# A change to a kernel

A Trainium2 kernel in Tile for eight cores. Each change is traced through the code before it is run; then its result is given, and at the end why.

## The inputs

From the reference program:

~~~python
kernel_name = 'mk_conv_preact_d2_conv_nchw64_r2_425499'
~~~

The reference program's inputs, by name, type and shape, before any split over the cores:

~~~text
x: bfloat16 [16, 32, 128, 128]
L0_conv_att_w1: bfloat16 [17, 32]
L0_conv_bn_gamma: bfloat16 [17]
L0_conv_bn_beta: bfloat16 [17]
L0_conv_att_w2: bfloat16 [4, 17]
L0_conv_weight: bfloat16 [4, 32, 1, 3, 3]
L0_conv_conv1_w: bfloat16 [32, 32]
L0_conv_conv1_b: bfloat16 [32]
L1_conv_w_hidden: bfloat16 [192, 32]
L1_conv_w_dw: bfloat16 [192, 1, 3, 3]
L1_conv_norm_w: bfloat16 [64]
L1_conv_norm_b: bfloat16 [64]
L1_conv_w_out: bfloat16 [32, 64]
~~~

## The kernel

This version passes the check below.

~~~python
import numpy as np
import ml_dtypes
import concourse.bass as bass
import concourse.tile as tile
from concourse import mybir
from concourse.libnrt import (
    PhysicalAddress,
    get_dma_mask_from_physical,
    logical_to_physical_core_id,
)
F32 = mybir.dt.float32
BF16 = mybir.dt.bfloat16
AF = mybir.ActivationFunctionType
ALU = mybir.AluOpType
AX = mybir.AxisListType
GN_EPS = 1e-5
LN_EPS = 1e-5
BN_EPS = 1e-5
def input_shard_spec():
    return {"x": (("core_a", "core_b", "hbm"), None, None, None)}
def _dft_tables():
    py, px = np.meshgrid(np.arange(8), np.arange(8), indexing="ij")
    aq, ak, ci = [], [], []
    done = set()
    for ky in range(8):
        for kx in range(8):
            if (ky, kx) in done:
                continue
            done.add((ky, kx))
            done.add(((-ky) % 8, (-kx) % 8))
            th = 2 * np.pi * (ky * py + kx * px) / 8
            re, im = np.cos(th).ravel(), -np.sin(th).ravel()
            if ky % 4 == 0 and kx % 4 == 0:
                aq.append(re)
                ak.append(re)
                ci.append(re / 64)
                continue
            aq += [re, im, re, im]
            ak += [re, im, im, re]
            ci += [2 * re / 64, -2 * re / 64, 2 * im / 64, 2 * im / 64]
    pad = 128 - len(aq)
    z = [np.zeros(64)] * pad
    return np.array(aq + z), np.array(ak + z), np.array(ci + z)
def _constants():
    aq, ak, ci = _dft_tables()
    fq = np.concatenate([aq.T, aq.T], 0)
    fk = np.concatenate([ak.T, ak.T], 0)
    blk = np.kron(np.eye(2), np.ones((64, 64)))
    cent = np.eye(128) - blk / 64
    ones = np.kron(np.eye(2), np.ones((64, 32))) / 64
    bf = np.concatenate([fq, fk, ci, cent, ones, np.eye(128)], 1)
    sel = np.kron(np.ones((4, 4)), np.eye(32)) / 4
    f32 = np.concatenate([sel, np.eye(128)], 1)
    return bf.astype(ml_dtypes.bfloat16), f32.astype(np.float32)
def kernel(tc, ins, outs):
    nc = tc.nc
    out = outs[0]
    x = ins["x"]
    cbf_np, cf_np = _constants()
    cbf_d = nc.inline_tensor(cbf_np, name="dft_consts")
    cf_d = nc.inline_tensor(cf_np, name="sel_consts")
    import contextlib
    with contextlib.ExitStack() as es:
        E = es.enter_context
        const = E(tc.tile_pool(name="const", bufs=1))
        big = E(tc.tile_pool(name="big", bufs=2))
        mid = E(tc.tile_pool(name="mid", bufs=2))
        work = E(tc.tile_pool(name="work", bufs=3))
        small = E(tc.tile_pool(name="small", bufs=2))
        psum = E(tc.tile_pool(name="ps", bufs=1, space=bass.MemoryType.PSUM))
        dram = E(tc.tile_pool(name="dram", bufs=1, space=bass.MemoryType.DRAM))
        turn = [0]
        def ps(bank=None):
            if bank is None:
                bank = turn[0]
                turn[0] = (bank + 1) % 8
            return psum.tile([128, 512], F32, name=f"ps{bank}", tag=f"ps{bank}")
        gath = dram.tile([16, 32, 128, 128], BF16, name="gath")
        x4 = [mid.tile([128, 4, 10, 128], BF16, name="x4", tag="x4") for _ in range(2)]
        cbf = const.tile([128, cbf_np.shape[1]], BF16, name="cbf")
        cf = const.tile([128, 256], F32, name="cf")
        XS, XR, XW = 32 * 128 * 128, 128, 128
        xa = x[:, :, :, :]
        def load_x4(b):
            t = x4[b]
            def rows(s, g, n, r, k):
                off = xa.offset + b * XS + (s * 32 + g * 8 - 1 + r) * XR
                return bass.AP(xa.tensor, off, [[8 * XR, n], [128 * XR, 32], [1, k * XW]])
            for s in (1, 2):
                nc.sync.dma_start(t[:, s].rearrange("p r w -> p (r w)"), rows(s, 0, 4, 0, 10))
            nc.sync.dma_start(t[32:128, 0].rearrange("p r w -> p (r w)"), rows(0, 1, 3, 0, 10))
            nc.sync.dma_start(t[0:32, 0, 1:10].rearrange("p r w -> p (r w)"), rows(0, 0, 1, 1, 9))
            nc.sync.dma_start(t[0:96, 3].rearrange("p r w -> p (r w)"), rows(3, 0, 3, 0, 10))
            nc.sync.dma_start(t[96:128, 3, 0:9].rearrange("p r w -> p (r w)"), rows(3, 3, 1, 0, 9))
        eps = const.tile([128, 1], F32, name="eps")
        nc.vector.memset(eps[:], GN_EPS)
        for t in x4:
            nc.vector.memset(t[0:32, 0, 0, :], 0.0)
            nc.vector.memset(t[96:128, 3, 9, :], 0.0)
        load_x4(0)
        aw1_b = const.tile([32, 17], BF16, name="aw1_b")
        nc.scalar.dma_start(cf[:], cf_d[:, :])
        nc.scalar.dma_start(aw1_b[:], ins["L0_conv_att_w1"].rearrange("h c -> c h"))
        nc.scalar.preload_act_table_set("natural_log_exp_and_others")
        wk_b = const.tile([32, 37], BF16, name="wk_b")
        c1_b = const.tile([32, 32], BF16, name="c1_b")
        aw2_b = const.tile([17, 6], BF16, name="aw2_b")
        def col(name):
            return ins[name].rearrange("(h a) -> h a", a=1)
        nc.gpsimd.dma_start(c1_b[:], ins["L0_conv_conv1_w"][:, :])
        nc.gpsimd.dma_start(
            wk_b[:, 0:36].rearrange("c (k t) -> c k t", k=4),
            ins["L0_conv_weight"].rearrange("k c a i j -> c k (a i j)"),
        )
        nc.gpsimd.dma_start(wk_b[:, 36:37], col("L0_conv_conv1_b"))
        nc.gpsimd.dma_start(aw2_b[:, 0:4], ins["L0_conv_att_w2"].rearrange("k h -> h k"))
        nc.gpsimd.dma_start(aw2_b[:, 4:5], col("L0_conv_bn_gamma"))
        nc.gpsimd.dma_start(aw2_b[:, 5:6], col("L0_conv_bn_beta"))
        load_x4(1)
        nc.sync.dma_start(cbf[:], cbf_d[:, :])
        wh = const.tile([96, 2, 32], BF16, name="wh")
        wd = const.tile([96, 2, 9], BF16, name="wd")
        wo_b = const.tile([32, 64], BF16, name="wo_b")
        nwb_b = const.tile([64, 2], BF16, name="nwb_b")
        nc.gpsimd.dma_start(wh[:], ins["L1_conv_w_hidden"].rearrange("(h o) c -> o h c", h=2))
        nc.gpsimd.dma_start(
            wd[:], ins["L1_conv_w_dw"].rearrange("(h o) a i j -> o h (a i j)", h=2)
        )
        nc.gpsimd.dma_start(wo_b[:], ins["L1_conv_w_out"][:, :])
        nc.gpsimd.dma_start(nwb_b[:, 0:1], col("L1_conv_norm_w"))
        nc.gpsimd.dma_start(nwb_b[:, 1:2], col("L1_conv_norm_b"))
        fq, fk = cbf[:, 0:128], cbf[:, 128:256]
        ci = cbf[:, 256:320]
        cent = cbf[:, 320:448]
        ones = cbf[:, 448:512]
        identb = cbf[:, 512:640]
        sel, ident = cf[:, 0:128], cf[:, 128:256]
        def f32_of(t, name):
            f = const.tile(list(t.shape), F32, name=name)
            nc.scalar.copy(f[:], t[:])
            return f
        def l0_params():
            c1r = const.tile([32, 4, 32], F32, name="c1r")
            nc.scalar.copy(c1r[:], c1_b[:].unsqueeze(1).to_broadcast([32, 4, 32]))
            p = ps(4)
            nc.tensor.matmul(
                p[:, 0:32], c1r[:].rearrange("o g c -> o (g c)"), ident[0:32, 0:32], start=True, stop=True
            )
            c1T = const.tile([128, 32], F32, name="c1T")
            nc.scalar.copy(c1T[:], p[:, 0:32])
            wkf = f32_of(wk_b, "wkf")
            p = ps(5)
            nc.tensor.matmul(p[:, 0:37], sel[0:32, :], wkf[:], start=True, stop=True)
            wk = const.tile([128, 37], F32, name="wk")
            nc.scalar.activation(wk[:], p[:, 0:37], AF.Copy, scale=4.0)
            aw1 = f32_of(aw1_b, "aw1")
            aw2 = const.tile([17, 6], F32, name="aw2")
            nc.scalar.activation(aw2[:, 0:4], aw2_b[:, 0:4], AF.Copy, scale=1.0 / 30.0)
            nc.scalar.activation(aw2[:, 4:5], aw2_b[:, 4:5], AF.Copy, scale=float(1.0 / np.sqrt(1.0 + BN_EPS)))
            nc.scalar.copy(aw2[:, 5:6], aw2_b[:, 5:6])
            return c1T, wk, aw1, aw2
        def l1_params():
            whs = const.tile([96, 2, 9, 32], BF16, name="whs")
            for h in range(2):
                nc.gpsimd.tensor_tensor(
                    whs[:, h],
                    wh[:, h, :].unsqueeze(1).to_broadcast([96, 9, 32]),
                    wd[:, h, :].unsqueeze(2).to_broadcast([96, 9, 32]),
                    op=ALU.mult,
                )
            w1 = const.tile([96, 3, 192], BF16, name="w1")
            for h in range(2):
                p = ps(4 + h)
                for dy in range(3):
                    nc.tensor.matmul(
                        p[0:96, dy * 96 : dy * 96 + 96],
                        whs[:, h, dy * 3 : dy * 3 + 3, :].rearrange("o j c -> o (j c)"),
                        identb[0:96, 0:96],
                        start=True,
                        stop=True,
                    )
                nc.scalar.copy(
                    w1[:, :, h * 96 : h * 96 + 96],
                    p[0:96, 0:288].rearrange("p (d o) -> p d o", d=3),
                )
            p = ps(6)
            for h in range(2):
                O = slice(h * 64, h * 64 + 64)
                nc.tensor.matmul(p[O, 0:32], wo_b[:], identb[0:32, 0:32], start=True, stop=True,
                                 tile_position=(0, h * 64), skip_group_check=True)
                nc.tensor.matmul(p[O, 32:34], identb[0:64, 0:64], nwb_b[:], start=True, stop=True,
                                 tile_position=(0, h * 64), skip_group_check=True)
            nwr = const.tile([128, 34], F32, name="nwr")
            nc.scalar.copy(nwr[:], p[:, 0:34])
            wn = const.tile([128, 64], BF16, name="wn")
            wb = const.tile([128, 64], BF16, name="wb")
            for i, t in enumerate((wn, wb)):
                nc.gpsimd.memset(t[:], 0.0)
                for h in range(2):
                    P = slice(h * 64, h * 64 + 64)
                    nc.scalar.activation(
                        t[P, h * 32 : h * 32 + 32], nwr[P, 0:32], AF.Copy, scale=nwr[P, 32 + i : 33 + i]
                    )
            return w1, wn, wb
        def gn_scalars(stats, tag, bias=None, bank=None):
            mv = small.tile([128, 2], F32, name="mv", tag=tag + "mv")
            nc.vector.bn_aggr(mv[:], stats[:])
            if bias is not None:
                nc.vector.tensor_tensor(mv[:, 0:1], mv[:, 0:1], bias, op=ALU.add)
            nc.vector.scalar_tensor_tensor(
                mv[:, 1:2], mv[:, 0:1], mv[:, 0:1], mv[:, 1:2], op0=ALU.mult, op1=ALU.add
            )
            p = ps(bank)
            nc.tensor.matmul(p[:, 0:2], sel, mv[:], start=True, stop=True)
            yield
            me = small.tile([128, 2], F32, name="me", tag=tag + "me")
            nc.vector.tensor_copy(me[:], p[:, 0:2])
            var = small.tile([128, 2], F32, name="var", tag=tag + "var")
            nc.vector.scalar_tensor_tensor(
                var[:, 0:1], me[:, 0:1], me[:, 0:1], me[:, 1:2], op0=ALU.mult, op1=ALU.subtract
            )
            r = small.tile([128, 2], F32, name="rn", tag=tag + "rn")
            nc.scalar.activation(var[:, 1:2], var[:, 0:1], AF.Ln, scale=-1.0, bias=eps[:])
            nc.scalar.activation(r[:, 0:1], var[:, 1:2], AF.Exp, scale=-0.5)
            yield
            nc.vector.scalar_tensor_tensor(
                r[:, 1:2], me[:, 0:1], -1.0, r[:, 0:1], op0=ALU.mult, op1=ALU.mult
            )
            return me, r
        def l0_stats(b):
            st = small.tile([128, 8, 6], F32, name="st0", tag="st0")
            def chunk(i):
                s, g = (1, 2, 0, 3)[i // 2], i % 2
                nc.vector.bn_stats(
                    st[:, i, :],
                    x4[b][:, s, 1 + 4 * g : 5 + 4 * g, :].rearrange("p r w -> p (r w)"),
                )
            return st, chunk
        def l0_xn():
            xn = mid.tile([128, 4, 10, 130], BF16, name="xn", tag="xn", bufs=2)
            nc.gpsimd.memset(xn[:, :, :, 0:1], 0.0)
            nc.gpsimd.memset(xn[:, :, :, 129:130], 0.0)
            return xn
        def l0_norm(b, xn, r, s, eng):
            eng.tensor_scalar(
                xn[:, s, :, 1:129], x4[b][:, s], r[:, 0:1], r[:, 1:2], op0=ALU.mult, op1=ALU.add
            )
            if s == 0:
                eng.memset(xn[0:32, 0, 0, :], 0.0)
            elif s == 3:
                eng.memset(xn[96:128, 3, 9, :], 0.0)
        def l0_weights(me, r, bank):
            pooled = small.tile([128, 1], F32, name="pooled", tag="pooled")
            nc.vector.scalar_tensor_tensor(
                pooled[:], me[:, 0:1], r[:, 0:1], r[:, 1:2], op0=ALU.mult, op1=ALU.add
            )
            p = ps(bank)
            nc.tensor.matmul(
                p[0:17, 0:128], aw1[:], pooled[0:32, :].to_broadcast([32, 128]), start=True, stop=True
            )
            ab = small.tile([17, 128], F32, name="att_ab", tag="att_ab")
            nc.scalar.activation(ab[:], p[0:17, 0:128], AF.Relu, scale=aw2[:, 4:5], bias=aw2[:, 5:6])
            sg = small.tile([128, 2], F32, name="sg", tag="sg")
            nc.scalar.activation(sg[:, 0:1], pooled[:], AF.Exp, scale=-1.0)
            yield
            p = ps(bank + 1)
            nc.tensor.matmul(p[:, 0:4], ab[:], aw2[:, 0:4], start=True, stop=True)
            yield
            mx = small.tile([128, 1], F32, name="att_mx", tag="att_mx")
            nc.vector.reduce_max(mx[:], p[:, 0:4], axis=AX.X, negate=True)
            ex = small.tile([128, 4], F32, name="att_ex", tag="att_ex")
            nc.scalar.activation(ex[:], p[:, 0:4], AF.Exp, bias=mx[:], accum_out=sg[:, 1:2])
            yield
            tap = small.tile([128, 9, 4], F32, name="tap", tag="tap")
            nc.vector.tensor_tensor(
                tap[:],
                wk[:, 0:36].rearrange("p (k t) -> p t k", k=4),
                ex[:].unsqueeze(1).to_broadcast([128, 9, 4]),
                op=ALU.mult,
            )
            nc.vector.scalar_tensor_tensor(
                sg[:, 0:1], sg[:, 0:1], 1.0, sg[:, 1:2], op0=ALU.add, op1=ALU.mult
            )
            agg = small.tile([128, 9], F32, name="agg", tag="agg")
            nc.vector.reduce_sum(agg[:], tap[:], axis=AX.X)
            nc.vector.reciprocal(sg[:, 0:1], sg[:, 0:1])
            w0 = small.tile([128, 9, 32], BF16, name="w0", tag="w0")
            nc.vector.scalar_tensor_tensor(
                w0[:],
                c1T[:].unsqueeze(1).to_broadcast([128, 9, 32]),
                sg[:, 0:1],
                agg[:].unsqueeze(2).to_broadcast([128, 9, 32]),
                op0=ALU.mult,
                op1=ALU.mult,
            )
            return w0
        def l0_conv(b, xn, half, pt):
            r0 = half * 4
            for t in (9, 0, 1, 2, 3, 4, 5, 6, 7, 8):
                ky, kx = divmod(t, 3)
                for g in range(4):
                    P = slice(g * 32, g * 32 + 32)
                    for s in range(4):
                        if t == 9:
                            w, src = identb[P, g * 32 : g * 32 + 32], x4[b][P, s, r0 + 1 : r0 + 5, :]
                        else:
                            w, src = w0s[b][P, t, :], xn[P, s, r0 + ky : r0 + ky + 4, kx : kx + 128]
                        nc.tensor.matmul(
                            pt[g][s * 32 : s * 32 + 32, :],
                            w,
                            src,
                            start=(t == 9),
                            stop=(t == 8),
                            tile_position=(g * 32, s * 32),
                        )
                yield
        def l0_out(half, pt, y4, g):
            r0 = g * 8 + half * 4
            nc.scalar.activation(
                y4[:, r0 : r0 + 4, 1:129],
                pt[g][:].rearrange("p (r w) -> p r w", r=4),
                AF.Identity,
                bias=wk[:, 36:37],
            )
        def new_y4():
            y4 = mid.tile([128, 32, 130], BF16, name="y4", tag="y4")
            nc.gpsimd.memset(y4[:, :, 0:1], 0.0)
            nc.gpsimd.memset(y4[:, :, 129:130], 0.0)
            return y4, small.tile([128, 8, 6], F32, name="st1", tag="st1")
        def new_y3():
            y3 = big.tile([96, 16, 130, 8], BF16, name="y3", tag="y3")
            nc.gpsimd.memset(y3[:, :, 0, :], 0.0)
            nc.gpsimd.memset(y3[:, :, 129, :], 0.0)
            return y3
        def l0_yn(y4, r, yn, d, q, n, eng):
            dst = yn[d][:, q * 4 : (q + n) * 4].rearrange("p k r x -> p r k x")
            c0 = d + q * 32
            src = y4[:, :, c0 : c0 + 32 * n].rearrange("p r (k x) -> p r k x", x=8)
            eng.tensor_scalar(dst, src, r[:, 0:1], r[:, 1:2], op0=ALU.mult, op1=ALU.add)
            if d == 0 and q == 0:
                eng.memset(yn[0][:, 0, :, 0:1], 0.0)
            elif d == 2 and q + n == 4:
                eng.memset(yn[2][:, 15, :, 7:8], 0.0)
        def l0_gather(yn, y3, d, q, n, eng):
            K = slice(q * 4, (q + n) * 4)
            for s in range(4):
                eng.dma_start(
                    y3[d * 32 : d * 32 + 32, K, 1 + s * 32 : 33 + s * 32, :],
                    yn[d][s * 32 : s * 32 + 32, K],
                )
        def new_yn():
            return [mid.tile([128, 16, 32, 8], BF16, name="yn", tag=f"yn{d}", bufs=1) for d in range(3)]
        class Step:
            def __init__(self, y3, y4, z, band, cg):
                self.y3, self.y4, self.z, self.band, self.cg = y3, y4, z, band, cg
                self.qk = work.tile([128, 8, 128], BF16, name="qk", tag="qk", bufs=3)
            def conv_qk(self, jj):
                p = ps()
                for k in range(2):
                    for h in range(2):
                        r0 = (2 * jj + h) * 32 + self.band * 8
                        q = k * 2 + h
                        for dy in range(3):
                            for a in range(2):
                                nc.tensor.matmul(
                                    p[a * 64 : a * 64 + 64, q * 128 : q * 128 + 128],
                                    self.y3[:, self.cg * 4 + k * 2 + a, r0 + dy : r0 + dy + 8, :].rearrange(
                                        "p r x -> p (r x)"
                                    ),
                                    w1[:, dy, 0:128],
                                    start=(dy == 0),
                                    stop=(dy == 2),
                                    tile_position=(0, a * 64),
                                    skip_group_check=True,
                                )
                nc.scalar.copy(
                    self.qk[:, jj * 4 : jj * 4 + 4, :], p[:].rearrange("p (q c) -> p q c", q=4)
                )
            def conv_v(self):
                p = ps()
                for dy in range(3):
                    for jj in range(2):
                        for h in range(2):
                            r0 = h * 32 + self.band * 8 + dy + jj * 64
                            src = self.y3[:, self.cg * 4 : self.cg * 4 + 4, r0 : r0 + 8, :]
                            nc.tensor.matmul(
                                p[h * 64 : h * 64 + 64, jj * 256 : jj * 256 + 256],
                                w1[:, dy, 128:192],
                                src.rearrange("p k r x -> p k (r x)"),
                                start=(dy == 0 and jj == 0),
                                stop=(dy == 2),
                                tile_position=(0, h * 64),
                                skip_group_check=True,
                            )
                self.v = work.tile([128, 512], BF16, name="v", tag="v", bufs=5)
                nc.vector.tensor_copy(self.v[:], p[:])
            def dft(self):
                qp = [ps() for _ in range(2)]
                self.kp = [ps() for _ in range(2)]
                for i, (pp, f) in enumerate(((qp, fq), (self.kp, fk))):
                    for a in range(2):
                        P = slice(a * 64, a * 64 + 64)
                        nc.tensor.matmul(
                            pp[a][:].rearrange("p (q c) -> p q c", q=8),
                            f[P, :],
                            self.qk[P, :, i * 64 : i * 64 + 64],
                            start=True,
                            stop=True,
                            tile_position=(a * 64, 0),
                        )
                self.qh = work.tile([128, 2, 512], BF16, name="qh", tag="qh", bufs=2)
                for a in range(2):
                    nc.scalar.copy(self.qh[:, a, :], qp[a][:])
                self.prod = work.tile([128, 2, 512], BF16, name="prod", tag="prod", bufs=3)
            def products(self, a):
                nc.vector.tensor_tensor(
                    self.prod[:, a, :], self.kp[a][:], self.qh[:, a, :], op=ALU.mult
                )
            def inverse(self):
                p = ps()
                for jk in range(4):
                    for a in range(2):
                        c0 = jk * 128 + a * 64
                        for h in range(2):
                            h0 = jk * 128 + h * 64
                            nc.tensor.matmul(
                                p[h * 64 : h * 64 + 64, c0 : c0 + 64],
                                self.prod[:, a, h0 : h0 + 64],
                                ci,
                                start=True,
                                stop=True,
                                tile_position=(0, h * 64),
                                skip_group_check=True,
                            )
                self.ob = work.tile([128, 512], BF16, name="ob", tag="ob", bufs=3)
                nc.scalar.copy(self.ob[:], p[:])
            def center(self):
                oc = ps()
                for h in range(2):
                    H = slice(h * 64, h * 64 + 64)
                    nc.tensor.matmul(oc[H], cent[:, H], self.ob[:], start=True, stop=True,
                                     tile_position=(0, h * 64), skip_group_check=True)
                self.sq = work.tile([128, 512], BF16, name="sq", tag="sq", bufs=3)
                nc.scalar.activation(self.sq[:], oc[:], AF.Square)
                self.g = work.tile([128, 512], BF16, name="g", tag="g", bufs=3)
                nc.vector.tensor_tensor(self.g[:], oc[:], self.v[:], op=ALU.mult)
            def project(self):
                self.fin = ps()
                self.dp = ps()
                for dst, w, src in (
                    (self.dp[:, 0:256], wb[:], self.v),
                    (self.fin[:, 256:512], ones, self.sq),
                    (self.fin[:, 0:256], wn[:], self.g),
                ):
                    for jj in range(2):
                        O = slice(jj * 64, jj * 64 + 64)
                        nc.tensor.matmul(
                            dst[O], w, src[:, jj * 256 : jj * 256 + 256],
                            start=True, stop=True, tile_position=(0, jj * 64), skip_group_check=True,
                        )
                rs = work.tile([128, 256], F32, name="rs", tag="rs", bufs=2)
                nc.scalar.activation(rs[:], self.fin[:, 256:512], AF.Ln, bias=eps[:])
                nc.scalar.activation(rs[:], rs[:], AF.Exp, scale=-0.5)
                self.rs = rs
            def finish(self):
                t = work.tile([128, 256], F32, name="t", tag="t", bufs=2)
                nc.vector.tensor_tensor(t[:], self.fin[:, 0:256], self.rs[:], op=ALU.mult)
                nc.vector.tensor_tensor(t[:], t[:], self.dp[:, 0:256], op=ALU.add)
                b0, c0 = self.band * 8, self.cg * 32
                nc.gpsimd.tensor_tensor(
                    self.z[:, :, c0 : c0 + 32].rearrange("p r (k x) -> p k r x", k=4),
                    t[:].rearrange("p (k r x) -> p k r x", k=4, r=8),
                    self.y4[:, b0 : b0 + 8, 1 + c0 : 33 + c0].rearrange("p r (k x) -> p k r x", k=4),
                    op=ALU.add,
                )
        pieces = [(b, band) for b in range(2) for band in range(4)]
        def rows_of(t, band):
            return t.rearrange("o (s d r) w -> d s o (r w)", s=4, d=4)[band]
        def send(cc, i, z):
            b, band = pieces[i]
            zf = z[:].rearrange("p r w -> p (r w)")
            for arm in tc.SwitchCoreId([mybir.EngineType.Pool, mybir.EngineType.SP]):
                rank = arm.logical % 8
                node0 = arm.logical - rank
                phys = [
                    logical_to_physical_core_id(node0 + r, arm.node_id_4, trn_type="TRN2")
                    for r in range(8)
                ]
                masks = [0] + [get_dma_mask_from_physical(phys[r], phys[0]) for r in range(1, 8)]
                if rank == 0:
                    if i == 0:
                        cc.wait_entry_barrier(synchronizes=[gath[:]])
                    for k in range(4):
                        nc.sync.dma_start(rows_of(out[b], band)[k], zf[k * 32 : k * 32 + 32])
                    n = sum(m.bit_count() for m in masks)
                    cc.wait_inc(cc.sems[i], n, acquire=[gath[r] for r in range(2 + b, 16, 2)])
                    for r in range(1, 8):
                        nc.sync.dma_start(
                            rows_of(out[2 * r + b], band), rows_of(gath[2 * r + b], band)
                        )
                else:
                    pa = PhysicalAddress.from_phys(phys[0], node_id=arm.node_id_4)
                    cc.remote_dma(
                        rows_of(gath[2 * rank + b], band),
                        zf,
                        remote_sem=cc.sems[i],
                        pid=pa.pnc,
                        routing_id=pa.rid,
                        dma_engine_mask=masks[rank],
                    )
        ET = mybir.EngineType
        with tc.manual_schedule(engines={ET.PE, ET.Activation, ET.DVE, ET.SP}):
            def run(gen, fill=lambda: None):
                try:
                    while True:
                        next(gen)
                        fill()
                except StopIteration as e:
                    return e.value
            def take(gen, n):
                for _ in range(n):
                    next(gen)
            ys = [new_y4(), new_y4()]
            y3s = [new_y3(), new_y3()]
            xns = [l0_xn(), l0_xn()]
            c1T, wk, aw1, aw2 = l0_params()
            st0, chunk0 = l0_stats(0)
            st1, chunk1 = l0_stats(1)
            for i in range(8):
                chunk0(i)
            todo = [lambda i=i: chunk1(i) for i in range(8)]
            def fill():
                if todo:
                    todo.pop(0)()
            w0s = {}
            def l0_half(b, half, bank, order):
                p = [ps(bank + g) for g in range(4)]
                conv = l0_conv(b, xns[b], half, p)
                next(conv)
                yield
                run(conv)
                for g, k in zip(range(4), order):
                    yield
                    l0_out(half, p, ys[b][0], g)
                    nc.vector.bn_stats(ys[b][1][:, half * 4 + k, :], p[k][:])
            gn = gn_scalars(st0, "g0", bank=6)
            next(gn)
            fill()
            next(gn)
            fill()
            me, r = run(gn)
            att = l0_weights(me, r, 4)
            next(att)
            l0_norm(0, xns[0], r, 3, nc.gpsimd)
            l0_norm(0, xns[0], r, 0, nc.vector)
            l0_norm(0, xns[0], r, 2, nc.vector)
            next(att)
            half0 = l0_half(0, 0, 0, (1, 0, 3, 2))
            next(half0)
            l0_norm(0, xns[0], r, 1, nc.vector)
            next(att)
            fill()
            w0s[0] = run(att)
            half1 = l0_half(0, 1, 4, (1, 0, 3, 2))
            next(half0)
            take(half1, 2)
            while todo:
                fill()
            gn = gn_scalars(st1, "g0", bank=0)
            next(gn)
            run(half0)
            next(gn)
            take(half1, 2)
            me, r1 = run(gn)
            att = l0_weights(me, r1, 1)
            for s in range(3):
                l0_norm(1, xns[1], r1, s, nc.gpsimd)
            run(half1)
            next(att)
            gn1 = gn_scalars(ys[0][1], "g1", bias=wk[:, 36:37], bank=3)
            next(gn1)
            l0_norm(1, xns[1], r1, 3, nc.vector)
            next(att)
            next(gn1)
            next(att)
            w1, wn, wb = l1_params()
            _, r = run(gn1)
            y4 = ys[0][0]
            yn = new_yn()
            l0_yn(y4, r, yn, 0, 0, 2, nc.vector)
            l0_gather(yn, y3s[0], 0, 0, 2, nc.sync)
            l0_yn(y4, r, yn, 1, 0, 2, nc.vector)
            l0_gather(yn, y3s[0], 1, 0, 2, nc.gpsimd)
            w0s[1] = run(att)
            half0 = l0_half(1, 0, 4, (1, 0, 3, 2))
            half1 = l0_half(1, 1, 0, (1, 0, 3, 2))
            take(half0, 2)
            take(half1, 2)
            l0_yn(y4, r, yn, 2, 0, 2, nc.vector)
            l0_gather(yn, y3s[0], 2, 0, 2, nc.sync)
            for d in range(3):
                l0_yn(y4, r, yn, d, 2, 2, nc.vector)
                l0_gather(yn, y3s[0], d, 2, 2, nc.gpsimd if d == 1 else nc.sync)
            run(half0)
            run(half1)
            y4, sty = ys[1]
            turn[0] = 4
            with tc.collective(
                replica_groups=[list(range(8))], shared_outs=[gath[:]], sems=len(pieces)
            ) as cc:
                plan, zs = [], []
                for b, band in pieces:
                    zs.append(None)
                    for cg in range(4):
                        plan.append((len(zs) - 1, b, band, cg))
                steps = {}
                N = len(plan)
                for n in range(N + 3):
                    new = None
                    if n < N:
                        i, b, band, cg = plan[n]
                        if cg == 0:
                            zs[i] = work.tile([128, 8, 128], BF16, name="z", tag="z", bufs=3)
                        new = steps[n] = Step(y3s[b], ys[b][0], zs[i], band, cg)
                    prev, old, last = (steps.get(n - k) for k in (1, 2, 3))
                    if prev:
                        prev.dft()
                        prev.products(0)
                        prev.products(1)
                    if old:
                        old.inverse()
                    if new:
                        new.conv_qk(0)
                        new.conv_qk(1)
                    if old:
                        old.center()
                    if new:
                        new.conv_v()
                    if last:
                        last.project()
                        last.finish()
                        steps.pop(n - 3)
                        i, b, band, cg = plan[n - 3]
                        if cg == 3:
                            send(cc, i, zs[i])
                    if n == 0:
                        gn1 = gn_scalars(sty, "g1", bias=wk[:, 36:37])
                        next(gn1)
                        yn = new_yn()
                    if n == 1:
                        next(gn1)
                    if n == 2:
                        _, r = run(gn1)
                    if 2 <= n <= 13:
                        q, d = divmod(n - 2, 3)
                        l0_yn(y4, r, yn, d, q, 1, nc.vector)
                        if q % 2 == 1:
                            l0_gather(yn, y3s[1], d, q - 1, 2, nc.sync)
~~~

## The check

Each version is built for the chip and then run in the instruction-level simulator with its race detector on. The run must end, and the outputs must be finite and agree with the reference within bounds. A version can fail by a data race, a semaphore race, a deadlock, NaN or inf, wrong values, a read of memory that it has not written, or a refusal by the build. The simulator fills memory that was never written with NaN and refuses most reads of bytes that still belong to an earlier tile. Tile gives a tile its slot at its first write; tiles of one tag take their slots in the order in which the code first writes them, while other ready work may be reordered; a deadlock over slots is found when the kernel is built.

## Change 1, to the kernel above

~~~diff
--- before.py
+++ after.py
@@ -350,12 +350,17 @@
                 )
         def new_yn():
             return [mid.tile([128, 16, 32, 8], BF16, name="yn", tag=f"yn{d}", bufs=1) for d in range(3)]
+        bank = dict(q0=0, q1=1, k0=2, k1=3, inv=4, qk0=5, qk1=0, oc=1, v=6, fin=4, dp=7)
+        def next_banks():
+            b = dict(bank)
+            bank.update(q0=b["qk0"], q1=b["qk1"], k0=b["k0"], k1=b["k1"], inv=b["oc"], qk0=b["v"],
+                        qk1=b["qk0"], oc=b["qk1"], v=b["fin"], fin=b["oc"], dp=b["dp"])
         class Step:
             def __init__(self, y3, y4, z, band, cg):
                 self.y3, self.y4, self.z, self.band, self.cg = y3, y4, z, band, cg
                 self.qk = work.tile([128, 8, 128], BF16, name="qk", tag="qk", bufs=3)
             def conv_qk(self, jj):
-                p = ps()
+                p = ps(bank["qk0" if jj == 0 else "qk1"])
                 for k in range(2):
                     for h in range(2):
                         r0 = (2 * jj + h) * 32 + self.band * 8
@@ -377,7 +382,7 @@
                     self.qk[:, jj * 4 : jj * 4 + 4, :], p[:].rearrange("p (q c) -> p q c", q=4)
                 )
             def conv_v(self):
-                p = ps()
+                p = ps(bank["v"])
                 for dy in range(3):
                     for jj in range(2):
                         for h in range(2):
@@ -393,10 +398,10 @@
                                 skip_group_check=True,
                             )
                 self.v = work.tile([128, 512], BF16, name="v", tag="v", bufs=5)
-                nc.vector.tensor_copy(self.v[:], p[:])
+                nc.scalar.copy(self.v[:], p[:])
             def dft(self):
-                qp = [ps() for _ in range(2)]
-                self.kp = [ps() for _ in range(2)]
+                qp = [ps(bank["q0"]), ps(bank["q1"])]
+                self.kp = [ps(bank["k0"]), ps(bank["k1"])]
                 for i, (pp, f) in enumerate(((qp, fq), (self.kp, fk))):
                     for a in range(2):
                         P = slice(a * 64, a * 64 + 64)
@@ -417,7 +422,7 @@
                     self.prod[:, a, :], self.kp[a][:], self.qh[:, a, :], op=ALU.mult
                 )
             def inverse(self):
-                p = ps()
+                p = ps(bank["inv"])
                 for jk in range(4):
                     for a in range(2):
                         c0 = jk * 128 + a * 64
@@ -433,9 +438,9 @@
                                 skip_group_check=True,
                             )
                 self.ob = work.tile([128, 512], BF16, name="ob", tag="ob", bufs=3)
-                nc.scalar.copy(self.ob[:], p[:])
+                nc.vector.tensor_copy(self.ob[:], p[:])
             def center(self):
-                oc = ps()
+                oc = ps(bank["oc"])
                 for h in range(2):
                     H = slice(h * 64, h * 64 + 64)
                     nc.tensor.matmul(oc[H], cent[:, H], self.ob[:], start=True, stop=True,
@@ -445,8 +450,8 @@
                 self.g = work.tile([128, 512], BF16, name="g", tag="g", bufs=3)
                 nc.vector.tensor_tensor(self.g[:], oc[:], self.v[:], op=ALU.mult)
             def project(self):
-                self.fin = ps()
-                self.dp = ps()
+                self.fin = ps(bank["fin"])
+                self.dp = ps(bank["dp"])
                 for dst, w, src in (
                     (self.dp[:, 0:256], wb[:], self.v),
                     (self.fin[:, 256:512], ones, self.sq),
@@ -604,7 +609,6 @@
             run(half0)
             run(half1)
             y4, sty = ys[1]
-            turn[0] = 4
             with tc.collective(
                 replica_groups=[list(range(8))], shared_outs=[gath[:]], sems=len(pieces)
             ) as cc:
@@ -615,20 +619,27 @@
                         plan.append((len(zs) - 1, b, band, cg))
                 steps = {}
                 N = len(plan)
-                for n in range(N + 3):
+                for n in range(N + 4):
                     new = None
                     if n < N:
                         i, b, band, cg = plan[n]
                         if cg == 0:
                             zs[i] = work.tile([128, 8, 128], BF16, name="z", tag="z", bufs=3)
                         new = steps[n] = Step(y3s[b], ys[b][0], zs[i], band, cg)
-                    prev, old, last = (steps.get(n - k) for k in (1, 2, 3))
+                    prev, old, last, done = (steps.get(n - k) for k in (1, 2, 3, 4))
                     if prev:
                         prev.dft()
+                    if old:
+                        old.inverse()
+                    if done:
+                        done.finish()
+                        steps.pop(n - 4)
+                        i, b, band, cg = plan[n - 4]
+                        if cg == 3:
+                            send(cc, i, zs[i])
+                    if prev:
                         prev.products(0)
                         prev.products(1)
-                    if old:
-                        old.inverse()
                     if new:
                         new.conv_qk(0)
                         new.conv_qk(1)
@@ -638,13 +649,9 @@
                         new.conv_v()
                     if last:
                         last.project()
-                        last.finish()
-                        steps.pop(n - 3)
-                        i, b, band, cg = plan[n - 3]
-                        if cg == 3:
-                            send(cc, i, zs[i])
+                    next_banks()
                     if n == 0:
-                        gn1 = gn_scalars(sty, "g1", bias=wk[:, 36:37])
+                        gn1 = gn_scalars(sty, "g1", bias=wk[:, 36:37], bank=bank["oc"])
                         next(gn1)
                         yn = new_yn()
                     if n == 1:
~~~

### Trace

1. The hunks, in order.
   - A dict `bank` and `next_banks()` are added; they name PSUM tags `ps0`..`ps7`, each with one slot (`bufs=1`).
   - `conv_qk` takes `qk0`/`qk1`; `conv_v` takes `v`, and its evacuation moves from Vector to Scalar.
   - `dft` takes `q0,q1,k0,k1`; `inverse` takes `inv`, and the `ob` copy moves from Scalar to Vector.
   - `center` takes `oc`; `project` takes `fin` and `dp`.
   - `turn[0] = 4` is removed.
   - The loop runs to `N + 4`; `finish` and `send` move one trip later, between `inverse` and `products`.
   - `next_banks()` ends each trip's step work, and the `gn1` tile gets `bank=bank["oc"]`.

2. The rotation, run by hand. The right-hand sides all come from the old copy `b`. Columns are q0,q1 / inv / qk0,qk1 / oc / v / fin; k0,k1 stay 2,3 and dp stays 7.
   - n=0: 0,1 / 4 / 5,0 / 1 / 6 / 4
   - n=1: 5,0 / 1 / 6,5 / 0 / 4 / 1
   - n=2: 6,5 / 0 / 4,6 / 5 / 1 / 0
   - n=3: 4,6 / 5 / 1,4 / 6 / 0 / 5
   - n=4: 1,4 / 6 / 0,1 / 4 / 5 / 6
   - n=5 equals n=0, so the period is 5. The last trip, n=35, is the n=0 row.

3. Does a `fin` tile, now read one trip after `project`, block a tile that is written before that read? Ahead of `done.finish()` in the next trip stand q0, q1, k0, k1 and inv.
   - fin 4 from row 0 against 5,0,2,3,1: clear.
   - fin 1 from row 1 against 6,5,2,3,0: clear.
   - fin 0 from row 2 against 4,6,2,3,5: clear.
   - fin 5 from row 3 against 1,4,2,3,6: clear.
   - fin 6 from row 4 against 0,1,2,3,4: clear.
   - `dp` on 7 is rewritten only in `project`, after `finish` of the same trip.
   The delayed finish closes for PSUM.

4. Within one trip, tags repeat: in row 0, q0 and qk1 are both 0, q1 and oc both 1, inv and fin both 4. Each earlier tile's reader (`qh` on Scalar, `ob` on Vector) is issued before the later tile's first write, and needs nothing from that later tile. The k tiles are read by `products` before the next trip's `dft`. These are ordered by the tile releases.

5. SBUF slots with the longer life.
   - `rs` (bufs=2) is written in `project` at n and read in `finish` at n+1: two slots suffice.
   - `v` (bufs=5) is written at trip n for step n and last read in `project` at n+3: four live.
   - `sq` and `g` (3) live one trip further; `prod` (3) is written at n and read at n+1.
   - `t` is local to `finish`.
   - `z` (3) is first written in the `finish` of cg 0 and sent at the `finish` of cg 3, so pieces follow each other as before, one trip later.
   No shortage.

6. The moved copies are legal: Scalar reads PSUM into bf16 SBUF for `v`, and Vector does so for `ob`. The PSUM page of the Trainium skill allows reads from both engines.

7. Does the later `send` hold back the SP gathers for `y3s[1]`? Sends fall at n=7, 11, and so on; gathers at n=5,6,7 and 11,12,13. On rank 0 the `wait_inc` at n=7 waits for the other ranks' piece 0, which needs no later work of rank 0. No cycle. The last send is at n=35, step 31, inside `range(N + 4)`.

8. The statistics tile. At the end of trip 0 stand `next_banks()` and then
   `gn1 = gn_scalars(sty, "g1", bias=wk[:, 36:37], bank=bank["oc"])`.
   The dict has already advanced, so the argument is row 1's oc, which is `b["qk1"]` = 0. `next(gn1)` runs through `nc.tensor.matmul(p[:, 0:2], sel, mv[:], ...)` and stops at the first `yield`. So the tile under `ps0` is written at the end of trip 0. Its predecessor there, qk1 of trip 0, is evacuated by Scalar already, so this write proceeds.

9. When is that tile read? The reader is `nc.vector.tensor_copy(me[:], p[:, 0:2])`, after the `yield`. It is issued by the `next(gn1)` under `if n == 1`, at the end of trip 1, after all step work of that trip.

10. What else takes `ps0` in trip 1 before that? `oc` itself does not: `old` is None at n=1, so `center` does not run. But row 1 also has q1 = `b["qk1"]` = 0, and `prev` is step 0, so `prev.dft()` does run. It calls `ps(bank["q1"])` = `ps(0)`, and the TensorE matmul into `pp[1]` of the q pair is the first write of that new tile. The tag has one slot, so this matmul waits for the release of the gn tile, which waits for the `me` copy.

11. Can the `me` copy go first? The block is `tc.manual_schedule(engines={ET.PE, ET.Activation, ET.DVE, ET.SP})`, so Vector keeps the written order. Ahead of the copy in trip 1, Vector has `prev.products(0)` and `prev.products(1)`. `products(1)` reads `self.qh[:, 1, :]`, which Scalar copies from `qp[1]`, the tile whose matmul is waiting. The cycle is:
   - q1 matmul waits for the `ps0` release;
   - the release waits for the `me` copy;
   - the `me` copy stands behind `products(1)` on Vector;
   - `products(1)` waits for the `qh` copy;
   - the `qh` copy waits for the q1 matmul.

12. Was this cycle in the earlier version? There `turn[0] = 4` gave conv_qk 4 and 5, conv_v 6, gn 7 in trip 0, then dft 0..3, conv_qk 4,5 and conv_v 6 in trip 1. Bank 7 was untouched until the copy, so the cycle is new.

13. Weighing. Rotation, finish delay, SBUF buffers and send order close. The gn tile on bank 0 across trip 1's `dft` does not: every edge of its cycle is fixed by written order or data, on every core and every schedule. It should be met when the build allots slots, before any value is computed. A deadlock over `ps0` is forecast.

Verdict before the run: it deadlocks (chance of passing: 4 in 100).

### Result

The version deadlocked.

~~~text
concourse.bass_interp.DeadlockException: Deadlock detected!
Tile ps0_1149 (needed by I-1153, InstMatmult from kernel.py::408) is waiting for a slot of tag 'ps0' (without tag= or offset=, a tile's tag is its name) of pool 'ps' (bufs=1); all of that tag's slots are held by ps0_1142.
If the tiles on a line above must be live at the same time, raise bufs= for their tag or give some of them another tag.
Core 0, ins I-1154, InstMatmult from kernel.py::408 deadlocked waiting for instruction I-1153, InstMatmult from kernel.py::408 to start in instruction I-1154
Core 0, ins I-1155, InstMatmult from kernel.py::408 deadlocked waiting for instruction I-1154, InstMatmult from kernel.py::408 to start in instruction I-1155
Core 0, ins I-1158, InstTensorCopy from kernel.py::418 deadlocked waiting for instruction I-1153, InstMatmult from kernel.py::408 to complete in instruction I-1158
Core 0, ins I-1160, InstTensorTensor from kernel.py::421 deadlocked waiting for instruction I-1154, InstMatmult from kernel.py::408 to complete in instruction I-1160
Core 0, ins I-1161, InstTensorTensor from kernel.py::421 deadlocked waiting for instruction I-1155, InstMatmult from kernel.py::408 to complete in instruction I-1161
Core 0, ins I-1161, InstTensorTensor from kernel.py::421 deadlocked waiting for instruction I-1158, InstTensorCopy from kernel.py::418 to complete in instruction I-1161
Core 0, ins I-1161, InstTensorTensor from kernel.py::421 deadlocked waiting for instruction I-1160, InstTensorTensor from kernel.py::421 to start in instruction I-1161
Core 0, ins I-1163, InstMatmult from kernel.py::370 deadlocked waiting for instruction I-1155, InstMatmult from kernel.py::408 to start in instruction I-1163
Core 0, ins I-1164, InstMatmult from kernel.py::370 deadlocked waiting for instruction I-1163, InstMatmult from kernel.py::370 to start in instruction I-1164
Core 0, ins I-1165, InstMatmult from kernel.py::370 deadlocked waiting for instructio
~~~

## Trying a fix

Steps 8 to 11 found it: held tile ps0_1142 is the statistics tile, ps0_1149 the q1 tile of matmul I-1153, I-1158 its `qh` copy, I-1161 `products(1)`. A bank untouched through trip 1 serves for the statistics; `dp`, always 7, is first written in trip 3.

~~~diff
--- before.py
+++ after.py
@@ -652,5 +652,5 @@
                     next_banks()
                     if n == 0:
-                        gn1 = gn_scalars(sty, "g1", bias=wk[:, 36:37], bank=bank["oc"])
+                        gn1 = gn_scalars(sty, "g1", bias=wk[:, 36:37], bank=bank["dp"])
                         next(gn1)
                         yn = new_yn()
~~~

Bank 7 was last used by the convolution `half0`, whose readers are issued before the loop. Trip 1 takes only 5, 0, 2, 3, 6, 5 and 4, so the `me` copy is reached, and `project` rewrites 7 in trip 3. No tile or byte is added. The remaining risk is a hidden fault in the rotation or the delayed `finish`; the order of uses, walked through all five rows, shows no second cycle. Chance of passing: 93 in 100.

The patched version passed the check.

The run confirms the cause: with the statistics tile on bank 7 the version builds and passes, though it was not run on a chip. The patch cures the fault for the check. It adds no order on `ps0` and gives up no part of the change: the rotation and the delayed `finish` stay. The pass does not prove each hunk alone. The printed code shows no other place with this slip.

## Why change 1 failed

The rule that decides the case: a one-slot tag admits its next tile once the earlier tile's last access, here a read, has finished, and that access must not stand, on an engine kept in written order, behind work that needs the next tile. It comes from `bufs=1` on the PSUM pool, from `tc.manual_schedule` and from the message's slot line.

Before the change, `turn[0] = 4` and the turn counter put the statistics tile on bank 7, which no step work took before the `me` copy. The argument `bank["oc"]`, evaluated after `next_banks()`, put it on bank 0, which trip 1's `dft` takes.

On a chip. The build stops while the instructions are being ordered, so no program exists and nothing reaches a chip.

The trace in hindsight. The cause is right, and steps 8 to 11 decided it.

Step 7 is false in "the `wait_inc` at n=7 waits": `cc.wait_inc` only declares the count and holds no engine; the later SP reads of the acquired `gath` slices wait. Its conclusion of no cycle stands. Step 5's "`sq` and `g` (3) live one trip further" does not hold as an effect of the change: in both versions `center` writes them two trips after the step begins and `project` reads them in the third. Its conclusion of no shortage stands.

The recounted bank rows, the period of 5, the sends at n = 7 and 11, the gathers at 5 to 7 and 11 to 13, and step 12's use of bank 7 agree with the code. The simulator pass of the patched version settles that the rotation and the delayed `finish` build and run together.

To carry over. When a one-slot tag is handed to a tile whose reader is issued later, list every tile of that tag first written in between, and check whether the reader stands, on its in-order engine, behind work that needs one of them. Evaluate a rotating bank name by the row that holds at the call, here the one after the rotation.
